# A change to a kernel

A Trainium2 kernel in raw Bass. Each change is traced through the code before it is run; then its result is given, and at the end why.

## The inputs

From the reference program:

~~~python
kernel_name = 'mk_conv_attn_hybrid_d2_conv_nchw512_r2_44bffa'
~~~

The reference program's inputs, by name, type and shape:

~~~text
x: float32 [4, 256, 32, 32]
L0_conv_wq: float32 [32, 256]
L0_conv_wk: float32 [32, 256]
L0_conv_wv: float32 [256, 256]
L0_conv_gamma: float32 [1]
L1_attn_gn_scale: float32 [256]
L1_attn_gn_bias: float32 [256]
L1_attn_w_qkv: float32 [256, 768]
L1_attn_b_qkv: float32 [768]
L1_attn_w_proj: float32 [256, 256]
L1_attn_b_proj: float32 [256]
L1_ffn_Wr: float32 [256, 8]
L1_ffn_br: float32 [8]
L1_ffn_W1: float32 [8, 256, 1024]
L1_ffn_b1: float32 [8, 1024]
L1_ffn_W2: float32 [8, 1024, 256]
L1_ffn_b2: float32 [8, 256]
~~~

## The kernel

This version passes the check below. Parts that the changes do not touch are left out, as marked.

~~~python
from contextlib import ExitStack
import numpy as np
import concourse.bass as bass
from concourse import mybir
F32 = mybir.dt.float32
F32R = mybir.dt.float32r
I32 = mybir.dt.int32
ALU = mybir.AluOpType
ACT = mybir.ActivationFunctionType
AX = mybir.AxisListType
P = 128
B, C, N = 4, 256, 1024
CT = C // P
NB = N // P
HALF = 512
D = 32
# ... lines 17 to 28 left out
LN_EPS, GN_EPS = 1e-5, 1e-5
SCALE = float(1.0 / np.sqrt(D))
RSQRT_SEED = float(0x5F3759DF)
class Steps:
    def __init__(self, eng, sem, base=0):
        self.eng, self.sem, self.base, self.n = eng, sem, base, 0
    def did(self, ins):
        self.n += 1
        ins.then_inc(self.sem, 1)
    def wait(self):
        self.eng.wait_ge(self.sem, self.base + self.n)
def raw(ap):
    return ap.bitcast(F32)
def flat(bank_pair):
    return bank_pair.rearrange("p a n -> p (a n)")
def rsqrt(nc, steps, out, v, tmp):
    steps.did(nc.vector.tensor_scalar(tmp.bitcast(I32), v.bitcast(I32), 1, None, ALU.logical_shift_right))
    steps.wait()
    steps.did(nc.vector.tensor_scalar(out.bitcast(I32), tmp.bitcast(I32), -1.0, RSQRT_SEED, ALU.mult, ALU.add))
    steps.wait()
    for _ in range(3):
        steps.did(nc.vector.tensor_tensor(tmp, out, out, ALU.mult))
        steps.wait()
        steps.did(nc.vector.scalar_tensor_tensor(tmp, tmp, -0.5, v, ALU.mult, ALU.mult))
        steps.wait()
        steps.did(nc.vector.scalar_tensor_tensor(out, tmp, 1.5, out, ALU.add, ALU.mult))
        steps.wait()
class Phase:
    def __init__(self, nc, ctx, tag):
        self.nc, self.ctx, self.tag = nc, ctx, tag
    def sb(self, name, shape, dt=F32):
        return self.ctx.enter_context(self.nc.sbuf_tensor(self.tag + name, shape, dt))
    def ps(self, name, shape):
        return self.ctx.enter_context(self.nc.psum_tensor(self.tag + name, shape, F32))
    def sems(self, *names):
        got = [self.ctx.enter_context(self.nc.semaphore(self.tag + n)) for n in names]
# ... lines 65 to 82 stand in the diff
        last = nc.tensor.transpose(dst[:, j // 4, j % 4 * P:(j % 4 + 1) * P], blocks(j), ident[:, :])
    return last
def by_token(nc, dst, src, w, q):
    for j in range(4):
        for t in range(CT):
# ... lines 88 to 92 left out
LEAD = 2 * NB - 2
EARLY = 2
STACK_DMAS = 7
class Heads:
    def __init__(self, nc, ctx, memory):
# ... lines 98 to 104 left out
        self.stack_in = [sems.sems(f"stack_in{s}") for s in range(SLOTS)]
        self.maxrow_in = [sems.sems(f"maxrow_in{s}") for s in range(SLOTS)]
        self.pe_max, self.pe_maxt, self.a_mrow = sems.sems("pe_max", "pe_maxt", "a_mrow")
        self.v_max, self.v_mh, self.v_mrow = sems.sems("v_max", "v_mh", "v_mrow")
    def sb(self, name, shape, dt=F32):
        return self.memory.enter_context(self.nc.sbuf_tensor("s_" + name, shape, dt, side="right"))
# ... lines 111 to 114 left out
    def loaded(self, sem_of, per, t, j):
        return sem_of[j % SLOTS], (t + j // SLOTS + 1) * per
    def load(self, sp, io, t, j):
# ... lines 118 to 120 left out
        for st, parts in zip(self.stk[s], ((q_hi, q_lo, q_hi), (k_hi, k_hi, k_lo))):
            for r, part in enumerate(parts):
                sp.dma_start(raw(st[r * D:(r + 1) * D, :]), part).then_inc(self.stack_in[s], 16)
        sp.dma_start(self.vh[s][:, :, :],
                     io["v_scr"][:, bass.ds(h, 1)].rearrange("p o (j d) -> p (o j) d", d=D)).then_inc(self.stack_in[s], 16)
    def maxima(self, pe, ps_m, g, s, nb, first=False):
        n_st, m_st = self.stk[s]
        for half in range(2):
            if not first:
                pe.wait_ge(self.v_max, 2 * g + half - 1)
            self.nc.tensor.matmul(ps_m[:, half, :], n_st[0:STACK, nb * P:(nb + 1) * P],
                                  m_st[0:STACK, half * HALF:(half + 1) * HALF], start=True, stop=True).then_inc(self.pe_max, 1)
    def block_max(self, dve, ps_m, g, k, nb):
        for half in range(2):
            dve.wait_ge(self.pe_max, 2 * g + half + 1)
            self.nc.vector.tensor_reduce(self.nmax[k][:, nb, half:half + 1], ps_m[:, half, :], AX.X, ALU.max,
                                         negate=True).then_inc(self.v_max, 1)
    def least(self, dve, t, j, first=False):
        h, nm = SLOTS * t + j, self.nmax[j % 2]
        dve.wait_ge(self.v_max, 2 * NB * (h + 1))
        if not first:
            dve.wait_ge(self.pe_maxt, h)
        self.nc.vector.tensor_reduce(self.nmaxes[:, :], nm[:, :, :], AX.X, ALU.min).then_inc(self.v_mh, 1)
    def max_turn(self, pe, dst, ident, t, j):
        pe.wait_ge(self.v_mh, SLOTS * t + j + 1)
        self.nc.tensor.transpose(dst[0:NB, 0:P], self.nmaxes[:, :], ident[:, :]).then_inc(self.pe_maxt, 1)
    def row_hi(self, act, src, t, j, first=False):
        act.wait_ge(self.pe_maxt, SLOTS * t + j + 1)
        if not first:
            act.wait_ge(*self.loaded(self.maxrow_in, 32, t, j - 1))
        self.nc.scalar.activation(self.mrow[0][:, :], src[0:NB, 0:P], ACT.Copy).then_inc(self.a_mrow, 1)
    def row_lo(self, dve, src, t, j):
        dve.wait_ge(self.a_mrow, SLOTS * t + j + 1)
        self.nc.vector.tensor_tensor(self.mrow[1][:, :], src[0:NB, 0:P], raw(self.mrow[0][:, :]), ALU.subtract).then_inc(self.v_mrow, 1)
    def max_rows(self, sp, t, j):
        sp.wait_ge(self.v_mrow, SLOTS * t + j + 1)
        for part in range(2):
            sp.dma_start(raw(self.stk[j % SLOTS][0][STACK + part:STACK + part + 1, :]),
                         raw(self.mrow[part][:, :])).then_inc(self.maxrow_in[j % SLOTS], 16)
def conv_phase(nc, io, keep, hd):
    with ExitStack() as ctx:
        ph = Phase(nc, ctx, "a_")
        sb, ps, sem = ph.sb, ph.ps, ph.sems
        ident, gmat = keep["ident"], sb("gmat", [P, P])
# ... lines 165 to 171 left out
        res, lnt = [sb(f"res{k}", [P, NB, C]) for k in range(2)], sb("lnt", [P, NB, C])
        h_c = lnt[:, :, :].rearrange("p j c -> p (j c)").rearrange("p (t n) -> p t n", t=CT)
        h_hi, h_lo = sb("h_hi", [P, CT, N], F32R), sb("h_lo", [P, CT, N], F32R)
# ... lines 175 to 185 left out
        bst, mv, gst = sb("bst", [P, NB, 6]), sb("mv", [P, NB, 2]), sb("gst", [P, CT, 2, 6])
        pause = sb("pause", [P, 1])
        var, rstd, tmp = sb("var", [P, NB]), sb("rstd", [P, NB]), sb("tmp", [P, NB])
        mvc, mg = sb("mvc", [P, CT, 2]), sb("mg", [P, CT])
        gdev, gw, gab = sb("gdev", [P, CT]), sb("gw", [P, CT]), sb("gab", [P, 2, CT])
        ps_e = [ps(f"ps_e{k}", [P, 2, HALF]) for k in range(2)]
        ps_m = ps("ps_m", [P, 2, HALF])
        ps_v = ps("ps_v", [P, 2, HALF])
        turned_max, sums = ps_v[0:2 * NB, 0, 0:P], ps_m[:, 0, 0:CT]
        qk0_in, v0_in, xc_half_in = sem("qk0_in", "v0_in", "xc_half_in")
        consts_in, xc_in, stack_in, maxrow_in = sem("consts_in", "xc_in", "stack_in", "maxrow_in")
        xt_in = [sem(f"xt_in{k}") for k in range(2)]
        spilled, v_stored = [sem(f"spilled{s}") for s in range(2)], hd.v_stored
        r_stored = [sem(f"r_stored{k}") for k in range(2)]
        pe_qk0, pe_v0, pe_max, pe_maxt = sem("pe_qk0", "pe_v0", "pe_max", "pe_maxt")
        pe_exp, pe_pv0, pe_lnt, pe_gn, pe_qk1, pe_v1 = sem("pe_exp", "pe_pv0", "pe_lnt", "pe_gn", "pe_qk1", "pe_v1")
        a_hi0, a_v0, a_mrow, a_exp, a_h, a_hi = sem("a_hi0", "a_v0", "a_mrow", "a_exp", "a_h", "a_hi")
        v_set, v_step, v_mh, v_lo0, v_max, v_split = sem("v_set", "v_step", "v_mh", "v_lo0", "v_max", "v_split")
# ... lines 204 to 212 stand in the diff
            (w_v1[:, :, :], io["w_v1"].rearrange("(t p) m -> p t m", p=P)),
            (b_qk1[:, :], io["b_qk1"]), (gnw[:, :, :], io["gnw"]),
            (b_v1[:, :], io["b_v1"].partition_broadcast(P)),
            (b_pr[:, :], io["b_pr"].partition_broadcast(P)),
            (gamma[:, :], io["gamma"].partition_broadcast(P)),
        ]
        all_consts = 16 * len(consts)
        with nc.Block() as block:
            @block.sync
            def _(sp):
                def image_in(b):
                    sp.dma_start(x_c[:, :, :], io["x_c"][b].rearrange("(t p) n -> p t n", p=P)).then_inc(xc_in, 16)
                def stacks(b):
# ... lines 226 to 230 left out
                    for st, parts in ((n_st, (k_hi, k_lo, k_hi)), (m_st, (q_hi, q_hi, q_lo))):
                        for r, part in enumerate(parts):
                            sp.dma_start(raw(st[r * D:(r + 1) * D, :]), raw(part)).then_inc(stack_in, 16)
# ... lines 234 to 237 left out
                                     raw(mrow[part * NB:(part + 1) * NB, :])).then_inc(maxrow_in, 16)
                def next_image(b):
                    if b < B:
                        sp.wait_ge(pe_v0, PIECES * b)
                        image_in(b)
# ... lines 243 to 249 stand in the diff
                            sp.dma_start(io["qk_scr"][k, part, b * NH + g * HG:b * NH + (g + 1) * HG].rearrange("h d n -> (h d) n"),
                                         raw(s[it % 2][:, :])).then_inc(spilled[it % 2], 16)
                    if b + 2 < B:
                        max_rows(b + 2)
                    sp.wait_ge(v_v1, 2 * b + 2)
# ... lines 255 to 257 left out
                for half, arrived in enumerate((xc_half_in, xc_in)):
                    cols = slice(half * HALF, (half + 1) * HALF)
# ... lines 260 to 268 left out
                for b in range(B):
                    if b == 2:
# ... lines 271 to 273 left out
                        for j in range(EARLY):
                            hd.load(sp, io, 0, j)
# ... lines 276 to 288 left out
            def _(pool):
# ... lines 290 to 295 left out
                for b in range(B):
                    r = res[b % 2]
                    pool.wait_ge(v_ln, b + 1)
                    nc.gpsimd.tensor_tensor(r[:, :, :], r[:, :, :], lnt[:, :, :], ALU.add).then_inc(g_res, 1)
                    pool.wait_ge(g_res, 2 * b + 1)
                    nc.gpsimd.tensor_tensor(r[:, :, :], r[:, :, :], over_blocks(b_pr[:, :], NB), ALU.add).then_inc(g_res, 1)
                    pool.wait_ge(g_res, 2 * b + 2)
                    pool.dma_start(io["r_scr"][b].rearrange("(j p) c -> p j c", p=P), r[:, :, :]).then_inc(r_stored[b % 2], 16)
                    if b + 2 < B:
                        pool.wait_ge(v_res0, NB * b + NB)
                        image_in(b + 2)
            @block.scalar
            def _(act):
                def project(b):
                    act.wait_ge(pe_qk0, b + 1)
                    if b:
                        act.wait_ge(stack_in, 96 * b)
                    nc.scalar.activation(hi0[:, :], flat(ps_m[0:2 * D]), ACT.Copy).then_inc(a_hi0, 1)
                def values_piece(b, n):
# ... lines 315 to 317 left out
                    nc.scalar.activation(val[b % 2][:, 2 * n:2 * n + 2, 0:C],
                                         ps_v[:, n % 2, :].rearrange("p (j c) -> p j c", c=C), ACT.Copy).then_inc(a_v0, 1)
                def max_rows(b):
# ... lines 321 to 323 left out
                    nc.scalar.activation(mrow[:, :], turned_max, ACT.Copy).then_inc(a_mrow, 1)
                def exponentials(b, after):
                    for m in range(NB):
                        act.wait_ge(pe_exp, b * NB + m + 1)
                        if b:
                            act.wait_ge(pe_pv0, NB * b)
                        nc.scalar.activation(expd[:, m, :], flat(ps_e[m % 2]), ACT.Exp).then_inc(a_exp, 1)
# ... lines 331 to 348 stand in the diff
                        nc.scalar.activation(hi[it % 2][:, :], flat(ps_e[it % 2]), ACT.Identity,
                                             bias=b_qk1[:, it:it + 1]).then_inc(a_hi, 1)
                project(0)
                for n in range(PIECES):
                    values_piece(0, n)
                act.wait_ge(consts_in, all_consts)
                nc.scalar.activation(w_qk1s[0][:, :, :, :].rearrange("p t g m -> p (t g m)"),
                                     w_qk1[:, :, :, :].rearrange("p t g m -> p (t g m)"), ACT.Copy).then_inc(a_whi, 1)
                nc.scalar.activation(w_v1s[0][:, :, :].rearrange("p t m -> p (t m)"),
                                     w_v1[:, :, :].rearrange("p t m -> p (t m)"), ACT.Copy).then_inc(a_whi, 1)
# ... lines 359 to 368 left out
            def _(pe):
                def project(b):
# ... lines 371 to 374 left out
                    if b:
                        pe.wait_ge(v_max, 2 * NB * b)
                    for half in range(2):
                        if b == 0 and half == 1:
                            pe.wait_ge(xc_in, 16)
                        for t in range(CT):
                            last = nc.tensor.matmul(ps_m[0:2 * D, half, :], w_qk0[:, t, :],
                                                    x_c[:, t, half * HALF:(half + 1) * HALF], start=(t == 0), stop=(t == CT - 1))
                    last.then_inc(pe_qk0, 1)
                def values_piece(b, n):
                    if b and n < 2:
                        pe.wait_ge(a_v0, PIECES * b)
                        pe.wait_ge(a_mrow, b)
                        if b >= 2:
                            pe.wait_ge(v_res0, NB * (b - 1))
# ... lines 390 to 397 left out
                def maxima(b, nb):
                    n_st, m_st = stk[b % 2]
                    if nb == 0:
                        pe.wait_ge(stack_in, 96 * b + 96)
                    for half in range(2):
                        if b + nb:
                            pe.wait_ge(v_max, 2 * (b * NB + nb) + half - 1)
                        nc.tensor.matmul(ps_m[:, half, :], n_st[0:STACK, nb * P:(nb + 1) * P],
                                         m_st[0:STACK, half * HALF:(half + 1) * HALF], start=True, stop=True).then_inc(pe_max, 1)
                def max_turn(b):
                    pe.wait_ge(v_split, b + 1)
                    if b == 0:
                        pe.wait_ge(a_v0, PIECES)
                    else:
                        pe.wait_ge(v_res0, NB * b - 1)
                    nc.tensor.transpose(turned_max, raw(msplit[:, :]), ident[:, :]).then_inc(pe_maxt, 1)
                def scores(b, m):
                    n_st, m_st = stk[b % 2]
                    if m == 0:
                        pe.wait_ge(maxrow_in, 32 * b + 32)
                        if b >= 2:
                            pe.wait_ge(v_v1, 2 * (b - 1))
                    if m >= 2:
                        pe.wait_ge(a_exp, b * NB + m - 1)
                    elif b:
                        pe.wait_ge(a_exp, b * NB)
                    for half in range(2):
                        last = nc.tensor.matmul(ps_e[m % 2][:, half, :], m_st[:, m * P:(m + 1) * P],
                                                n_st[:, half * HALF:(half + 1) * HALF], start=True, stop=True)
                    last.then_inc(pe_exp, 1)
                def outputs(b, j):
# ... lines 429 to 431 left out
                    if j >= 2:
                        pe.wait_ge(v_res0, NB * b + j - 1)
                    elif b == B - 1:
                        pe.wait_ge(v_res0, NB * b + j - 1)
                    for m in range(NB):
                        last = nc.tensor.matmul(ps_v[:, j % 2, 0:C + 1], expd[:, m, j * P:(j + 1) * P],
                                                val[b % 2][:, m, :], start=(m == 0), stop=(m == NB - 1))
                    last.then_inc(pe_pv0, 1)
                def norms(b, part):
                    if part == 0:
                        pe.wait_ge(v_ln, b + 1)
                        for t in range(CT):
# ... lines 444 to 457 stand in the diff
                        pe.wait_ge(v_lo, 4 * b + it - 1)
                    products = ((0, h_hi), (1, h_hi), (0, h_lo))
                    for i, (w, h) in enumerate(products):
                        if i == 2 and it == 0:
                            pe.wait_ge(v_hlo, 2 * b + 2)
                        for half in range(2):
                            for t in range(CT):
                                last = nc.tensor.matmul(ps_e[it % 2][:, half, :], w_qk1s[w][:, t, it, :],
                                                        h[:, t, half * HALF:(half + 1) * HALF],
                                                        start=(i == 0 and t == 0), stop=(i == 2 and t == CT - 1))
                    last.then_inc(pe_qk1, 1)
                def heads_v(b, q):
                    pe.wait_ge(v_lo, 4 * b + 3 + q)
                    for j in range(4):
                        toks = slice((4 * q + j) * P, (4 * q + j + 1) * P)
                        products = [(h[:, t, toks], w_v1s[w][:, t, :]) for h, w in ((h_hi, 0), (h_hi, 1), (h_lo, 0)) for t in range(CT)]
                        for i, (h, w) in enumerate(products):
# ... lines 475 to 483 stand in the diff
                for n in range(PIECES):
                    values_piece(0, n)
                pe.wait_ge(v_set, 1)
                for nb in range(NB):
                    maxima(0, nb)
                pe.wait_ge(consts_in, all_consts)
                for b in range(-1, B):
                    for j in range(NB if b >= 0 else 0):
                        outputs(b, j)
                        if b:
                            for part, n in precedes.get(j, ()):
# ... lines 495 to 500 stand in the diff
                            for part, n in follows.get(j, ()):
                                part(b - 1, n)
                            if b + 1 < B and j == NB - 2:
                                maxima(b + 1, NB - 1)
                    if b + 1 < B:
                        if b < 1:
                            max_turn(b + 1)
                        if b + 2 < B:
                            project(b + 2)
                        for m in range(NB):
# ... lines 511 to 529 stand in the diff
                    nc.vector.memset(raw(hd.stk[s][1][STACK:ROWS, :]), 1.0)
                for k in range(2):
                    nc.vector.memset(raw(stk[k][1][STACK:ROWS, :]), 1.0)
                    last = nc.vector.memset(val[k][:, :, C:C + 1], 1.0)
                last.then_inc(v_set, 1)
                st = Steps(dve, v_step)
                def project(b):
                    dve.wait_ge(a_hi0, b + 1)
                    nc.vector.tensor_tensor(lo0[:, :], flat(ps_m[0:2 * D]), raw(hi0[:, :]), ALU.subtract).then_inc(v_lo0, 1)
                def block_max(b, nb):
                    for half in range(2):
                        dve.wait_ge(pe_max, 2 * (b * NB + nb) + half + 1)
                        nc.vector.tensor_reduce(nmax[b % 2][:, nb, half:half + 1], ps_m[:, half, :], AX.X, ALU.max,
                                                negate=True).then_inc(v_max, 1)
                def split_max(b):
                    dve.wait_ge(v_max, 2 * (b * NB + NB))
# ... lines 546 to 553 left out
                def residual(b, j):
# ... lines 555 to 559 left out
                    st.did(nc.vector.reciprocal(rc[:, :], ps_v[:, j % 2, C:C + 1]))
                    st.wait()
                    st.did(nc.vector.tensor_tensor(rg[:, :], rc[:, :], gamma[:, :], ALU.mult))
                    st.wait()
                    nc.vector.scalar_tensor_tensor(res[b % 2][:, j, :], ps_v[:, j % 2, 0:C], rg[:, :], x_t[b % 2][:, j, :],
# ... lines 565 to 570 stand in the diff
                    if b:
                        dve.wait_ge(g_res, 2 * b - 1)
# ... lines 573 to 582 stand in the diff
                            nc.vector.bn_aggr(mvc[:, t, :], gst[:, t, :, :].rearrange("p a s -> p (a s)")).then_inc(v_gst, 1)
                        dve.wait_ge(v_gst, 2 * b + 2)
                    elif part == 1:
                        dve.wait_ge(pe_gn, 2 * b + 1)
                        nc.vector.tensor_copy(mg[:, :], sums).then_inc(v_sums, 1)
                        dve.wait_ge(v_sums, 2 * b + 1)
                        nc.vector.tensor_tensor(gdev[:, :], mvc[:, :, 0], mg[:, :], ALU.subtract).then_inc(v_gd1, 1)
                        dve.wait_ge(v_gd1, b + 1)
                        st.did(nc.vector.tensor_tensor(gdev[:, :], gdev[:, :], gdev[:, :], ALU.mult))
                        st.wait()
                        nc.vector.tensor_tensor(gw[:, :], gdev[:, :], mvc[:, :, 1], ALU.add).then_inc(v_gdev, 1)
                    else:
                        dve.wait_ge(pe_gn, 2 * b + 2)
                        nc.vector.tensor_scalar(var[:, 0:CT], sums, GN_EPS, None, ALU.add).then_inc(v_sums, 1)
                        dve.wait_ge(v_sums, 2 * b + 2)
                        rsqrt(nc, st, rstd[:, 0:CT], var[:, 0:CT], tmp[:, 0:CT])
                        st.did(nc.vector.tensor_tensor(gab[:, 0, :], rstd[:, 0:CT], gnw[:, :, 0], ALU.mult))
                        st.wait()
                        st.did(nc.vector.tensor_tensor(tmp[:, 0:CT], gab[:, 0, :], mg[:, :], ALU.mult))
                        st.wait()
                        nc.vector.tensor_tensor(gab[:, 1, :], gnw[:, :, 1], tmp[:, 0:CT], ALU.subtract).then_inc(v_gab, 1)
                def split_weights():
                    for n, (w, s) in enumerate(((w_qk1, w_qk1s), (w_v1, w_v1s))):
                        flat_w = lambda x: x[:, :, :, :].rearrange("p t g m -> p (t g m)") if n == 0 else x[:, :, :].rearrange("p t m -> p (t m)")
                        dve.wait_ge(a_whi, n + 1)
                        nc.vector.tensor_tensor(flat_w(s[1]), flat_w(w), raw(flat_w(s[0])), ALU.subtract).then_inc(v_wlo, 1)
# ... lines 609 to 614 stand in the diff
                def heads_qk(b, it):
                    dve.wait_ge(a_hi, 4 * b + it + 1)
                    nc.vector.scalar_tensor_tensor(lo[it % 2][:, :], flat(ps_e[it % 2]), b_qk1[:, it:it + 1],
                                                   raw(hi[it % 2][:, :]), ALU.add, ALU.subtract).then_inc(v_lo, 1)
                def heads_v(b, q):
                    dve.wait_ge(pe_v1, 2 * b + q + 1)
                    if b:
                        dve.wait_ge(v_stored, 16 * b)
                    nc.vector.tensor_tensor(vhead[:, :, 4 * q:4 * q + 4, :].rearrange("p h j d -> p j h d"),
# ... lines 624 to 632 stand in the diff
                split_max(0)
                dve.wait_ge(consts_in, all_consts)
                project(1)
                split_weights()
                for b in range(B):
                    for j in range(NB):
                        if b:
                            for part, n in precedes.get(j, ()):
                                part(b - 1, n)
                        if b + 1 < B and not (b and j == NB - 1):
# ... lines 643 to 648 stand in the diff
                                part(b - 1, n)
# ... lines 650 to 670 stand in the diff
        sb, ps, sem = ph.sb, ph.ps, ph.sems
        HEADS = B * NH
        ident, ones = keep["ident"], sb("ones", [P, D])
        hd.slots(range(EARLY, SLOTS))
        stk, vh = hd.stk, hd.vh
# ... lines 676 to 681 left out
        ps_m, ps_e = keep["ps_v0"], [keep["ps_v1"], ps("ps_e1", [P, 2, HALF])]
        ps_o = [ps(f"ps_o{k}", [P, HALF]) for k in range(2)]
        stack_in, maxrow_in = hd.stack_in, hd.maxrow_in
        ones_in = sem("ones_in")
        pe_exp, pe_pv, pe_sum, pe_ot = sem("pe_exp", "pe_pv", "pe_sum", "pe_ot")
        a_exp, a_o, g_add = sem("a_exp", "a_o", "g_add")
        v_rc, v_norm = sem("v_rc", "v_norm")
        g_set, g_zero, pad_in = sem("g_set", "g_zero", "pad_in")
# ... lines 690 to 694 left out
        assert len(consts) == OUTPUT_CONSTS
# ... lines 696 to 702 left out
        with nc.Block() as block:
            @block.sync
            def _(sp):
                sp.dma_start(ones[:, :], io["allones"][:, 0:D]).then_inc(ones_in, 16)
                def head(t, j, first=False, left=SLOTS):
                    h = SLOTS * t + j
                    if left >= 1:
                        hd.max_rows(sp, t, j + 1)
                    if not first:
                        if left >= SLOTS - 1:
                            sp.wait_ge(pe_exp, NB * h)
                            sp.wait_ge(pe_pv, NB * h)
                            hd.load(sp, io, t, j + SLOTS - 1)
# ... lines 716 to 720 left out
                sp.wait_ge(hd.v_stored, 16 * B)
# ... lines 722 to 730 left out
            def _(pool):
# ... lines 732 to 739 left out
                def head(t, j, first=False, left=SLOTS):
# ... lines 741 to 743 left out
                    for m in range(1, ADDED):
# ... lines 745 to 750 left out
                        nc.gpsimd.tensor_tensor(total[:, :], (expd[:, 0, :] if m == 1 else total[:, :]), expd[:, m, :],
                                                ALU.add).then_inc(g_add, 1)
                stream(pool, head)
            @block.scalar
            def _(act):
                def outputs(t, j):
# ... lines 757 to 759 left out
                    nc.scalar.activation(osum[:, :], ps_o[j % 2][:, :], ACT.Copy).then_inc(a_o, 1)
                def head(t, j, first=False, left=SLOTS):
                    h = SLOTS * t + j
                    for m in range(NB):
# ... lines 764 to 768 left out
                        nc.scalar.activation(expd[:, m, :], flat(ps_e[m % 2]), ACT.Exp, scale=SCALE).then_inc(a_exp, 1)
# ... lines 770 to 781 left out
            def _(pe):
# ... lines 783 to 795 left out
                def values(j, m):
                    for q in range(4):
                        mm = nc.tensor.matmul(ps_o[j % 2][q * D:(q + 1) * D, 0:QUARTER], vh[j % SLOTS][:, m, :],
                                              expd[:, m, q * QUARTER:(q + 1) * QUARTER], start=(m == 0), stop=(m == NB - 1))
                    if m < ADDED:
                        mm.then_inc(pe_pv, 1)
# ... lines 802 to 909 left out
def rows_out(pool, io, keep, sems, b):
    done = sems["last_scattered" if b == B - 1 else "scattered"]
# ... lines 912 to 914 left out
def output_phase(nc, io, keep, sems):
    with ExitStack() as ctx:
        ph = Phase(nc, ctx, "c_")
        sb, ps, sem = ph.sb, ph.ps, ph.sems
        ident, b_rt, w_pr, w_rt, vals_t, lnt = (keep[n] for n in ("ident", "b_rt", "w_pr", "w_rt", "vals_t", "lnt"))
        token_id, before, allones, expert_rev = (keep[n] for n in ("token_id", "before", "allones", "expert_rev"))
# ... lines 921 to 923 left out
        pos, prior = keep["pos"], keep["prior"]
        vals_c, l2_c, lg = keep["vals_c"], sb("l2_c", [P, CT, N]), sb("lg", [P, QUARTER])
        keep["res2"], keep["res3"] = sb("res2", [P, NB, C]), sb("res3", [P, NB, C])
        res = [keep[f"res{b}"] for b in range(B)]
        bst, mv = sb("bst", [P, NB, 6]), sb("mv", [P, NB, 2])
        pause = sb("pause", [P, 1])
        var, tmp = sb("var", [P, NB]), sb("tmp", [P, NB])
        rstd, shift = [sb(f"rstd{k}", [P, NB]) for k in range(2)], [sb(f"shift{k}", [P, NB]) for k in range(2)]
        ps_v = [keep[f"ps_v{k}"] for k in range(2)]
# ... lines 933 to 943 left out
        with nc.Block() as block:
# ... lines 945 to 965 left out
            def _(act):
                def values(b, t):
                    act.wait_ge(pe_vt, CT * b + t + 1)
                    if b and t == 0:
                        act.wait_ge(pe_pr, 2 * b)
                    nc.scalar.activation(vals_c[:, t, :], flat(ps_v[t]), ACT.Copy).then_inc(a_vt, 1)
                def normed(b):
                    act.wait_ge(v_shift, b + 1)
                    for half in range(2):
                        for j in range(4 * half, 4 * half + 4):
                            last = nc.scalar.activation(lnt[:, b * NB + j, 0:C], res[b][:, j, :], ACT.Identity,
                                                        scale=rstd[b % 2][:, j:j + 1], bias=shift[b % 2][:, j:j + 1])
# ... lines 978 to 1058 left out
            def _(dve):
# ... lines 1060 to 1075 left out
                def scale(b):
# ... lines 1077 to 1123 left out
def expert_phase(nc, io, keep, sems):
    with ExitStack() as ctx:
        def sb(name, shape, dt=F32):
            return ctx.enter_context(nc.sbuf_tensor(name, shape, dt))
        def ps(name, shape):
            return ctx.enter_context(nc.psum_tensor(name, shape, F32))
        def sem(name):
            return ctx.enter_context(nc.semaphore(name))
        w2, prior = keep["w2"], keep["prior"]
        ident = keep["ident"]
# ... lines 1134 to 1148 left out
        t_rows, pause = sb("t_rows", [P, C]), sb("pause", [P, 5])
# ... lines 1150 to 1174 left out
        with nc.Block() as block:
# ... lines 1176 to 1204 left out
            def _(pool):
# ... lines 1206 to 1235 left out
                def done(i, last=False):
# ... lines 1237 to 1254 left out
            def _(dve):
# ... lines 1256 to 1290 left out
                def biased(i, k):
                    e = expert(i)
                    dve.wait_ge(pe_hid, i + 1)
                    blocks = flat(ps_h[k]).rearrange("p (k n) -> p k n", n=P)
# ... lines 1295 to 1384 left out
def program(nc, io):
# ... lines 1386 to 1388 left out
    with ExitStack() as ctx:
        def kept(names):
            return {n: ctx.enter_context(nc.sbuf_tensor(n, shape, F32)) for n, shape in names}
# ... lines 1392 to 1395 left out
        sems = {n: ctx.enter_context(nc.semaphore(n)) for n in (
# ... lines 1397 to 1403 left out
        for k in range(2):
            keep[f"ps_v{k}"] = until_experts.enter_context(nc.psum_tensor(f"ps_v{k}", [P, 2, HALF], F32))
        keep["token_id"] = ctx.enter_context(nc.sbuf_tensor("token_id", [P, TB], I32))
# ... lines 1407 to 1409 left out
        keep["pos"] = ctx.enter_context(nc.sbuf_tensor("pos", [P, TB], I32))
# ... lines 1411 to 1413 left out
def kernel(**inputs):
# ... lines 1415 to 1419 left out
    get = lambda n: _np.asarray(inputs[n])
    wqkv = get("L1_attn_w_qkv").reshape(C, NH, 3, D)
    bqkv = get("L1_attn_b_qkv").reshape(NH, 3, D)
    part = _np.arange(P)
# ... lines 1424 to 1456 left out
~~~

## The check

Each version is built for the chip and then run in the instruction-level simulator with its race detector on. The run must end, and the outputs must be finite and agree with the reference within bounds. A version can fail by a data race, a semaphore race, a deadlock, NaN or inf, wrong values, a read of memory that it has not written, or a refusal by the build. The simulator fills memory that was never written with NaN and refuses most reads of bytes that still belong to an earlier tile.

## Change 1, to the kernel above

~~~diff
--- before.py
+++ after.py
@@ -65,18 +65,19 @@
         return got if len(got) > 1 else got[0]
 def over_blocks(row, n):
     return row.rearrange("p (o c) -> p o c", o=1).to_broadcast([P, n, row.shape[-1]])
-def layer_norm(nc, st, done, lnt, res, mv, var, rstd, tmp):
-    st.did(nc.vector.tensor_scalar(var[:, :], mv[:, :, 1], LN_EPS, None, ALU.add))
+def layer_norm(nc, st, done, lnt, res, mv, var, rstd, tmp, blocks=range(NB)):
+    some = slice(blocks[0], blocks[-1] + 1)
+    st.did(nc.vector.tensor_scalar(var[:, some], mv[:, some, 1], LN_EPS, None, ALU.add))
     st.wait()
-    rsqrt(nc, st, rstd[:, :], var[:, :], tmp[:, :])
-    for j in range(NB):
+    rsqrt(nc, st, rstd[:, some], var[:, some], tmp[:, some])
+    for j in blocks:
         last = nc.vector.tensor_scalar(lnt[:, j, :], res[:, j, :], mv[:, j, 0:1], rstd[:, j:j + 1],
                                        ALU.subtract, ALU.mult)
     last.then_inc(done, 1)
-def moments(nc, st, mv, bst, pause):
+def moments(nc, st, mv, bst, pause, blocks=range(NB)):
     st.wait()
     nc.vector.memset(pause[:, :], 0.0)
-    for j in range(NB):
+    for j in blocks:
         st.did(nc.vector.bn_aggr(mv[:, j, :], bst[:, j, :]))
 def turn(nc, dst, blocks, ident):
     for j in range(NB):
@@ -204,9 +205,12 @@
         v_res0, v_ln, v_gst, v_gd1, v_gdev, v_gab = sem("v_res0", "v_ln", "v_gst", "v_gd1", "v_gdev", "v_gab")
         v_lo, v_v1, v_sums, g_res = sem("v_lo", "v_v1", "v_sums", "g_res")
         a_whi, v_wlo, a_hhi, v_hlo = sem("a_whi", "v_wlo", "a_hhi", "v_hlo")
+        v_lnh, pe_lnh = sem("v_lnh", "pe_lnh")
         PIECES = 4
-        HEAD_BLOCKS = (2, 2, 2, 2, 2, 1, 1, 1, 1)
-        assert sum(HEAD_BLOCKS) == LEAD
+        HEAD_BLOCKS = (1, 1, 1, 1, 1, 1, 2, 0)
+        TAIL_BLOCKS = {("norms", 2): 2, ("qk", 0): 1, ("qk", 1): 1, ("qk", 2): 1, ("qk", 3): 1}
+        assert sum(HEAD_BLOCKS) == NB and NB + sum(TAIL_BLOCKS.values()) == LEAD
+        HALVES = (range(0, NB // 2), range(NB // 2, NB))
         consts = [
             (ident[:, :], io["ident"]), (gmat[:, :], io["gmat"]),
             (w_qk1[:, :, :, :], io["w_qk1"].rearrange("(t p) g m -> p t g m", p=P)),
@@ -243,7 +247,7 @@
                 def heads_out(b):
                     for it in range(4):
                         g, k = it // 2, it % 2
-                        if b == B - 1 and it == 3:
+                        if b == B - 1 and it == 0:
                             hd.max_rows(sp, 0, 0)
                         sp.wait_ge(v_lo, 4 * b + it + 1)
                         for part, s in enumerate((hi, lo)):
@@ -331,18 +335,17 @@
                         if after and 1 <= m <= PIECES:
                             values_piece(b + 1, m - 1)
                 def heads_in(b):
+                    if b == B - 1:
+                        hd.row_hi(act, ps_v[:, 0, :], 0, 0, first=True)
                     act.wait_ge(v_gab, b + 1)
                     act.wait_ge(g_res, 2 * b + 1)
                     if b:
                         act.wait_ge(pe_v1, 2 * b)
                     for t in range(CT):
-                        nc.scalar.activation(h_c[:, t, :], flat(ps_e[t]), ACT.Identity,
-                                             scale=gab[:, 0, t:t + 1], bias=gab[:, 1, t:t + 1]).then_inc(a_h, 1)
-                        act.wait_ge(a_h, 2 * b + t + 1)
-                        nc.scalar.activation(h_hi[:, t, :], h_c[:, t, :], ACT.Copy).then_inc(a_hhi, 1)
+                        for h, done in ((h_hi, a_hhi), (h_c, a_h)):
+                            nc.scalar.activation(h[:, t, :], flat(ps_e[t]), ACT.Identity,
+                                                 scale=gab[:, 0, t:t + 1], bias=gab[:, 1, t:t + 1]).then_inc(done, 1)
                     for it in range(4):
-                        if b == B - 1 and it == 3:
-                            hd.row_hi(act, ps_v[:, 0, :], 0, 0, first=True)
                         act.wait_ge(pe_qk1, 4 * b + it + 1)
                         if b or it >= 2:
                             act.wait_ge(spilled[it % 2], 64 * b + 32 * (it // 2))
@@ -444,14 +447,16 @@
                             turn(nc, ps_e[t], lambda j: lnt[:, j, t * P:(t + 1) * P], ident).then_inc(pe_lnt, 1)
                     else:
                         if b + 2 < B:
-                            pe.wait_ge(v_max, 2 * (NB * (b + 2) + part + 1))
-                        elif b == B - 1:
-                            pe.wait_ge(hd.v_max, 2 * sum(HEAD_BLOCKS[:part]))
+                            pe.wait_ge(v_max, 2 * (NB * (b + 2) + part))
+                        else:
+                            pe.wait_ge(hd.v_max, 2 * (part if b < B - 1 else NB))
                         pe.wait_ge(*((v_gst, 2 * b + 2), (v_gdev, b + 1))[part - 1])
                         nc.tensor.matmul(sums, gmat[:, :], (mvc[:, :, 0], gw[:, :])[part - 1], start=True, stop=True).then_inc(pe_gn, 1)
                         pe.wait_ge(v_sums, 2 * b + part)
                 def heads_qk(b, it):
                     pe.wait_ge(a_hhi, 2 * b + 2)
+                    if it < CT:
+                        pe.wait_ge(a_h, 2 * b + it + 1)
                     if b == 0 and it == 0:
                         pe.wait_ge(v_wlo, 2)
                     if it >= 2:
@@ -475,9 +480,24 @@
                             last = nc.tensor.matmul(ps_e[q][:, j // 2, j % 2 * C:(j % 2 + 1) * C], h, w,
                                                     start=(i == 0), stop=(i == len(products) - 1))
                     last.then_inc(pe_v1, 1)
-                precedes = {2: [(norms, 1)], 3: [(norms, 2)]}
-                follows = {0: [(norms, 0)], 5: [(heads_qk, 0), (heads_qk, 1)], 6: [(heads_qk, 2), (heads_qk, 3)],
-                           7: [(heads_v, 0), (heads_v, 1)]}
+                def turn_half(half):
+                    pe.wait_ge(*((v_lnh, 1), (v_ln, B))[half])
+                    if half == 0:
+                        pe.wait_ge(v_v1, 2 * (B - 1))
+                    for t in range(CT):
+                        for j in HALVES[half]:
+                            last = nc.tensor.transpose(ps_e[t][:, half, j % 4 * P:(j % 4 + 1) * P], lnt[:, j, t * P:(t + 1) * P], ident[:, :])
+                        last.then_inc(pe_lnh, 1)
+                def head_blocks(first, n):
+                    for g in range(first, first + n):
+                        if g % NB == 0:
+                            pe.wait_ge(*hd.loaded(hd.stack_in, 16 * STACK_DMAS, 0, g // NB))
+                        if g == 0:
+                            pe.wait_ge(v_max, 2 * NB * B)
+                        hd.maxima(pe, ps_m, g, g // NB, g % NB, first=(g == 0))
+                precedes = {1: [(norms, 1)], 2: [(norms, 2)]}
+                follows = {0: [(norms, 0)], 4: [(heads_qk, 0), (heads_qk, 1)], 5: [(heads_qk, 2), (heads_qk, 3)],
+                           6: [(heads_v, 0), (heads_v, 1)]}
                 pe.wait_ge(qk0_in, 16)
                 project(0)
                 pe.wait_ge(v0_in, 16)
@@ -495,6 +515,8 @@
                                 part(b - 1, n)
                         if b + 1 < B and not (b and j == NB - 1):
                             maxima(b + 1, j)
+                        if b == B - 1:
+                            head_blocks(sum(HEAD_BLOCKS[:j]), HEAD_BLOCKS[j])
                         if b and b + 1 < B and j == NB - 1:
                             max_turn(b + 1)
                         if b:
@@ -511,19 +533,23 @@
                             scores(b + 1, m)
                             if 1 <= m <= PIECES and b + 2 < B:
                                 values_piece(b + 2, m - 1)
-                last_image = [(norms, n) for n in range(3)] + [(heads_qk, n) for n in range(4)] + [(heads_v, n) for n in range(2)]
-                for i, (part, n) in enumerate(last_image):
-                    part(B - 1, n)
-                    first = sum(HEAD_BLOCKS[:i])
-                    for g in range(first, first + HEAD_BLOCKS[i]):
-                        if g % NB == 0:
-                            pe.wait_ge(*hd.loaded(hd.stack_in, 16 * STACK_DMAS, 0, g // NB))
-                        if g == 0:
-                            pe.wait_ge(v_max, 2 * NB * B)
-                        hd.maxima(pe, ps_m, g, g // NB, g % NB, first=(g == 0))
-                    if (part, n) == (heads_qk, 2):
-                        pe.wait_ge(v_res0, NB * B)
-                        hd.max_turn(pe, ps_v[:, 0, :], ident, 0, 0)
+                turn_half(0)
+                pe.wait_ge(v_res0, NB * B)
+                hd.max_turn(pe, ps_v[:, 0, :], ident, 0, 0)
+                turn_half(1)
+                done = NB
+                for n in (1, 2):
+                    norms(B - 1, n)
+                    more = TAIL_BLOCKS.get(("norms", n), 0)
+                    head_blocks(done, more)
+                    done += more
+                for n in range(4):
+                    heads_qk(B - 1, n)
+                    more = TAIL_BLOCKS.get(("qk", n), 0)
+                    head_blocks(done, more)
+                    done += more
+                for n in range(2):
+                    heads_v(B - 1, n)
             @block.vector
             def _(dve):
                 for s in range(EARLY):
@@ -565,6 +591,13 @@
                                                    ALU.mult, ALU.add).then_inc(v_res0, 1)
                     dve.wait_ge(v_res0, NB * b + j + 1)
                     st.did(nc.vector.bn_stats(bst[:, j, :], res[b % 2][:, j, :]))
+                def norm_half(half):
+                    b, blocks = B - 1, HALVES[half]
+                    moments(nc, st, mv, bst, pause, blocks)
+                    st.wait()
+                    if half == 0:
+                        dve.wait_ge(g_res, 2 * b - 1)
+                    layer_norm(nc, st, (v_lnh, v_ln)[half], lnt, res[b % 2], mv, var, rstd, tmp, blocks)
                 def first_norm(b):
                     moments(nc, st, mv, bst, pause)
                     st.wait()
@@ -573,10 +606,16 @@
                     layer_norm(nc, st, v_ln, lnt, res[b % 2], mv, var, rstd, tmp)
                 def norms(b, part):
                     if part == 0:
-                        for t in range(CT):
-                            dve.wait_ge(pe_lnt, 2 * b + t + 1)
+                        if b == B - 1:
                             for half in range(2):
-                                st.did(nc.vector.bn_stats(gst[:, t, half, :], ps_e[t][:, half, :]))
+                                for t in range(CT):
+                                    dve.wait_ge(pe_lnh, CT * half + t + 1)
+                                    st.did(nc.vector.bn_stats(gst[:, t, half, :], ps_e[t][:, half, :]))
+                        else:
+                            for t in range(CT):
+                                dve.wait_ge(pe_lnt, 2 * b + t + 1)
+                                for half in range(2):
+                                    st.did(nc.vector.bn_stats(gst[:, t, half, :], ps_e[t][:, half, :]))
                         st.wait()
                         nc.vector.memset(pause[:, :], 0.0)
                         for t in range(CT):
@@ -609,6 +648,7 @@
                 def split_h(b):
                     for t in range(CT):
                         dve.wait_ge(a_hhi, 2 * b + t + 1)
+                        dve.wait_ge(a_h, 2 * b + t + 1)
                         if b:
                             dve.wait_ge(pe_v1, 2 * b)
                         nc.vector.tensor_tensor(h_lo[:, t, :], h_c[:, t, :], raw(h_hi[:, t, :]), ALU.subtract).then_inc(v_hlo, 1)
@@ -624,9 +664,14 @@
                                             flat(ps_e[q]).rearrange("p (j h d) -> p j h d", h=NH, d=D),
                                             b_v1[:, :].rearrange("p (o h d) -> p o h d", o=1, d=D).to_broadcast([P, 4, NH, D]),
                                             ALU.add).then_inc(v_v1, 1)
-                precedes = {2: [(norms, 1)], 3: [(norms, 2)]}
-                follows = {0: [(norms, 0)], 4: [(lambda b, n: split_h(b), 0)], 5: [(heads_qk, 0), (heads_qk, 1)], 6: [(heads_qk, 2), (heads_qk, 3)],
-                           7: [(heads_v, 0), (heads_v, 1)]}
+                def head_blocks(first, n):
+                    for g in range(first, first + n):
+                        hd.block_max(dve, ps_m, g, g // NB, g % NB)
+                        if g == NB - 1:
+                            hd.least(dve, 0, 0, first=True)
+                precedes = {1: [(norms, 1)], 2: [(norms, 2)]}
+                follows = {0: [(norms, 0)], 3: [(lambda b, n: split_h(b), 0)], 4: [(heads_qk, 0), (heads_qk, 1)], 5: [(heads_qk, 2), (heads_qk, 3)],
+                           6: [(heads_v, 0), (heads_v, 1)]}
                 project(0)
                 for nb in range(NB):
                     block_max(0, nb)
@@ -643,6 +688,8 @@
                             block_max(b + 1, j)
                             if j == NB - 1:
                                 split_max(b + 1)
+                        if b == B - 1:
+                            head_blocks(sum(HEAD_BLOCKS[:j]), HEAD_BLOCKS[j])
                         residual(b, j)
                         if b:
                             for part, n in follows.get(j, ()):
@@ -650,21 +697,28 @@
                             if b + 1 < B and j == NB - 2:
                                 block_max(b + 1, NB - 1)
                                 split_max(b + 1)
-                    first_norm(b)
+                        if b == B - 1 and j == NB // 2 + 1:
+                            norm_half(0)
+                    if b + 1 < B:
+                        first_norm(b)
                     if b + 2 < B:
                         project(b + 2)
-                last_image = [(norms, n) for n in range(3)] + [(heads_qk, n) for n in range(4)] + [(heads_v, n) for n in range(2)]
-                for i, (part, n) in enumerate(last_image):
-                    part(B - 1, n)
-                    first = sum(HEAD_BLOCKS[:i])
-                    for g in range(first, first + HEAD_BLOCKS[i]):
-                        if (part, n) == (norms, 2) and g == first + 1:
-                            split_h(B - 1)
-                        hd.block_max(dve, ps_m, g, g // NB, g % NB)
-                        if g == NB - 1:
-                            hd.least(dve, 0, 0, first=True)
-                    if (part, n) == (heads_qk, 2):
-                        hd.row_lo(dve, ps_v[:, 0, :], 0, 0)
+                norm_half(1)
+                hd.row_lo(dve, ps_v[:, 0, :], 0, 0)
+                done = NB
+                for n in range(3):
+                    norms(B - 1, n)
+                    more = TAIL_BLOCKS.get(("norms", n), 0)
+                    head_blocks(done, more)
+                    done += more
+                split_h(B - 1)
+                for n in range(4):
+                    heads_qk(B - 1, n)
+                    more = TAIL_BLOCKS.get(("qk", n), 0)
+                    head_blocks(done, more)
+                    done += more
+                for n in range(2):
+                    heads_v(B - 1, n)
 def head_phase(nc, io, keep, sems, hd):
     with ExitStack() as ctx:
         ph = Phase(nc, ctx, "h_")
~~~

### Trace

1. Hunks in order.
- `layer_norm` and `moments` gain a `blocks` range over columns of `mv`, `var`, `rstd`, `tmp` and `lnt`.
- Semaphores `v_lnh` and `pe_lnh` are added. `HEAD_BLOCKS` has 8 entries, and `TAIL_BLOCKS` and `HALVES` are new.
- SP moves `hd.max_rows(sp, 0, 0)` from `it == 3` to `it == 0`.
- ACT moves `row_hi` to the head of `heads_in(3)`. `h_hi` and `h_c` are both computed from `ps_e[t]`.
- PE `norms` changes its `v_max` thresholds, `heads_qk` waits on `a_h`, `turn_half` and `head_blocks` are new, the parts move one j earlier, and the tail is rewritten.
- DVE gets `norm_half`, a split `norms(3, 0)`, an `a_h` wait in `split_h`, matching schedules and a rewritten tail.

2. Constants. `HEAD_BLOCKS` sums to 1·6+2+0 = 8 = NB. The tail is 2+4 = 6, and 8+6 = 14 = LEAD = 2·8−2. Both asserts hold, and the head phase still starts after 14 blocks. Blocks 8 to 13 are head 1, so only slots 0 and 1 are used, as EARLY = 2 loads.

3. Can PE at image 3, j=0 get head 0's stack? `head_blocks(0,1)` waits `stack_in[0] >= 112`. SP issues `hd.load` under `if b == 2`, in the SP loop. If `heads_out(2)` preceded it in that pass there would be a cycle, since `heads_out(2)` needs `heads_qk(2)`, which follows block 0 on PE. The `if` is the first printed statement of the loop body; lines 271-273 and 276-288 are left out, so their waits are not seen. The printed placement puts the loads ahead of image 2's spill.

4. `ps_m` in image 3. Block 0 waits `v_max >= 64`, all image maxima read; `block_max(3,7)` ran at image 2, j=6. At j=1 PE runs `norms(2,1)`, waiting `hd.v_max >= 2`. DVE ran `head_blocks(0,1)` at j=0, giving 2. The sums matmul writes bank 0, then PE waits `v_sums >= 5`, so block 1 cannot overwrite unread sums. At j=2 the threshold is 4, and block 1 is done at j=1. At j=6 blocks 6 and 7 run; block 7 half 0 waits 13, which is block 6 half 0. `least` then waits 16. PE and DVE have the same order in each j.

5. Images 1 and 2 with the parts moved. `norms(0,1)` at j=1 waits `v_max >= 2*(16+1) = 34`. At j=0 `maxima(2,0)` and `block_max(2,0)` brought it to 34. At j=2 it waits 36, reached by j=1. Thresholds drop by exactly the one step the calls moved.

6. The direct `h_hi`. ACT order is h_hi[0], h_c[0], h_hi[1], h_c[1]. Could PE overwrite `ps_e[0]` before `h_c` is read? `heads_qk(b,0)` waits `a_hhi >= 2b+2` and `a_h >= 2b+1`; `heads_qk(b,1)` waits `a_h >= 2b+2`. Both banks pairs are read by then. `split_h` waits on both semaphores before subtracting. An ACTIVATE into an F32R SBUF tile with pointer scale and bias was already used in kind: `hi` is written by Identity with a bias pointer. Values agree: the remainder is taken from the same affine result.

7. `split_h(b)` at j=3 on DVE blocks for ACT. ACT needs `v_gab` (DVE, j=2), `g_res >= 2b+1` (Pool, after `v_ln`) and an older `pe_v1`. None is produced later on DVE than j=3, so no cycle shows. ACT's own top-level order is in left-out lines 359-368.

8. `lnt` aliases `h_c`. `norm_half(0)` runs after residual(3,5) and writes lnt blocks 0-3. Earlier readers: Pool's image 2 add, covered by `g_res >= 5`; PE's turn of image 2, covered because `norms(2,0)` waited `pe_lnt`; and `split_h(2)`, at j=3 on DVE, which already waited for both `a_h` increments and whose own read is covered because `moments` waits on the later steps of residual(3,4) and residual(3,5). ACT no longer reads `h_c` at all. So nothing is left reading.

9. `norm_half` arithmetic. Half 0: `moments` waits all steps, aggregates 0-3, waits, then var/rstd/tmp columns 0:4 with `rsqrt` waiting on each step. `v_lnh` becomes 1. Half 1 uses columns 4:8, and `v_ln` becomes 4 = B. Every mv and bst column is written before use: residuals 0-5 precede half 0, and 6 and 7 precede half 1. Pool's image 3 wait `v_ln >= 4` covers both halves, since DVE runs in order.

10. `turn_half(0)` writes `ps_e[t]` bank 0 after `v_lnh >= 1` and `v_v1 >= 6`. `heads_v(2)` on DVE at j=6 supplies 6, the final read of ps_e by image 2. Is that a deadlock? DVE's heads_v(2) needs PE's, which was issued at j=6. `turn_half(1)` writes the other bank of each pair. `pe_lnh` runs 1,2,3,4, and DVE waits `2*half+t+1`, in the same order. `bn_stats` therefore reads finished banks.

11. The row maximum chain. PE `max_turn` waits `v_res0 >= 32` and `v_mh >= 1`, then writes ps_v bank 0; no later PE write to ps_v is in the printed tail. ACT `row_hi` waits `pe_maxt >= 1` at the start of `heads_in(3)`, before `v_gab`. DVE `row_lo` waits `a_mrow` before `norms(3,0)`. ACT therefore needs nothing from DVE after `row_lo`, and DVE needs nothing from ACT after `row_hi`: the order is consistent. `turn_half(1)` comes after `max_turn`, and `norm_half(1)` waits on neither. ACT and DVE read bank 0 in sequence, so the bank collision that the Trainium skill's PSUM page warns of is avoided.

12. SP `max_rows` at `it == 0` waits `v_mrow >= 1`, produced by step 11 with no dependence on image 3's spills. It writes rows 96 and 97 of stk[0]; the tail maxima read stk[1] rows 0 to 95. No overlap.

13. Tail. PE `norms(3,1)` waits `hd.v_max >= 16`, all of head 0, `v_gst >= 8`, then `v_sums >= 7`. `norms(3,2)` ends at `v_sums >= 8`, then blocks 8 and 9 run. DVE does the same, then `split_h(3)`, then four `heads_qk` with one block each. PE `heads_qk(3,0)` waits `v_hlo >= 8`; DVE reaches `split_h` once blocks 8 and 9 are done, which PE issued first. ACT waits `g_res >= 7` before overwriting lnt, and PE's reads precede through `pe_lnh`, gst and `v_gab`. `pe_lnt` stops at 6, and its only printed wait now serves b below 3.

14. Remaining: two more semaphores against the 256 on the core, of which some are reserved; the total cannot be formed from the printed lines. No SBUF or PSUM is added.

15. Weighing. No fault was found in any printed line. The riskiest new access is `norm_half(0)` writing `lnt` under its `h_c` alias, closed by `split_h`'s `a_h` wait and `dve.wait_ge(g_res, 2 * b - 1)`. The residual doubt is the unseen SP and ACT ordering behind steps 3 and 7, which could only give a hang. The forecast is a pass.

Verdict before the run: it passes the check (chance of passing: 86 in 100).

### Result

The version passed the check. It also gave the right result on a Trainium2 chip.

## Why change 1 passed

A near version failed with a data race:

~~~text
RaceCondition: Single-core race (core 0)
READ(a_lnt) without proper synchronization with prior op WRITE(a_lnt) which is Activation instruction #37, but this READ is only synchronized with Activation instructions through #36.
Prior Instruction I-316 : ACT Activation out=[dt.float32@a_lnt_set:[[2048, 128], [1, 1024]]] in=[dt.float32@a_ps_e0_set:[[1024, 128], [1, 1024]], dt.float32@a_gab_set+2:[[4, 128], [1, 1]], dt.float32@a_gab_set:[[4, 128], [1, 1]], 0] func=ActivationFunctionType.Identity  update:S[a_a_h]++1
[cut]
~~~

From that version to this one:

~~~diff
--- before.py
+++ after.py
@@ -649,4 +649,5 @@
                     for t in range(CT):
                         dve.wait_ge(a_hhi, 2 * b + t + 1)
+                        dve.wait_ge(a_h, 2 * b + t + 1)
                         if b:
                             dve.wait_ge(pe_v1, 2 * b)
~~~

The riskiest spot is DVE's read of `h_c` in `split_h`. The old ACT code wrote `h_c[t]` first, waited on `a_h`, then copied it into `h_hi`, so reaching an `a_hhi` count implied that `h_c[t]` was complete. The new loop `for h, done in ((h_hi, a_hhi), (h_c, a_h))` writes `h_hi[t]` first. `a_hhi >= 2b+t+1` now covers only that earlier instruction, and `dve.wait_ge(a_h, 2 * b + t + 1)` must cover `h_c[t]`.

The near version lacks exactly that line. Its message names the write to `a_lnt`, the storage behind `h_c`, by an Identity from `a_ps_e0` with bias `a_gab_set+2` and scale `a_gab_set`: that is t=0, updating `a_h`. The reader was synchronized only through ACT #36, while the write is #37. The reader is likely `split_h`'s subtract at t=0; the message does not print it.

The deciding rule comes from the code and the message: a wait on one instruction's semaphore does not cover a later instruction on that engine. PE is protected separately, by its own `a_h` waits in `heads_qk` before it overwrites `ps_e`.

The trace in hindsight. The forecast was right. Step 6 decided it: it named both waits in `split_h`, and the near version's race confirms that the `a_h` wait is needed. Step 11 is false in "needs nothing from DVE after `row_lo`": `heads_in(3)` next waits `v_gab >= 4`, set by DVE's `norms(3,2)` after `row_lo`. Its "DVE needs nothing from ACT after `row_hi`" is false too: `split_h(3)` waits `a_hhi` and `a_h` up to 8. The order is still acyclic: `row_hi`, `row_lo`, `norms`, `v_gab`, the `h_hi` and `h_c` writes, `split_h`. Steps 3 and 7 rested partly on left-out SP and ACT lines; the pass shows no hang in the version run.

To carry over. When a change swaps the order of two writes on one engine, recheck each reader on another engine that waited only on the formerly later write: if it also reads what the other instruction writes, it needs a wait that covers the instruction that is now last.
